# A change to a kernel

A Trainium2 kernel in raw Bass. Each change is traced through the code before it is run; then its result is given, and at the end why.

## The inputs

The reference program's inputs, by name, type and shape:

~~~text
x: float32 [16, 64, 256]
ctx_2048: float32 [16, 64, 256]
g_xattn: float32 [1]
g_ffn: float32 [1]
L0_xattn_ln_w: float32 [256]
L0_xattn_ln_b: float32 [256]
L0_xattn_wq: float32 [2048, 256]
L0_xattn_wq_scale: float32 []
L0_xattn_q_in_scale: float32 [256]
L0_xattn_wqx: float32 [2048, 256]
L0_xattn_wqx_scale: float32 []
L0_xattn_qx_in_scale: float32 [256]
L0_xattn_wk: float32 [1024, 256]
L0_xattn_wk_scale: float32 []
L0_xattn_k_in_scale: float32 [256]
L0_xattn_wv: float32 [1024, 256]
L0_xattn_wv_scale: float32 []
L0_xattn_v_in_scale: float32 [256]
L0_xattn_w_kv_x: float32 [2048, 256]
L0_xattn_qln_w: float32 [128]
L0_xattn_qln_b: float32 [128]
L0_xattn_kln_w: float32 [128]
L0_xattn_kln_b: float32 [128]
L0_xattn_qxln_w: float32 [128]
L0_xattn_qxln_b: float32 [128]
L0_xattn_kxln_w: float32 [128]
L0_xattn_kxln_b: float32 [128]
L0_xattn_wproj: float32 [256, 4096]
L0_xattn_proj_w_scale: float32 []
L0_xattn_proj_in_scale: float32 []
L0_xattn_proj_smooth: float32 [4096]
L0_ffn_router_w: float32 [16, 256]
L0_ffn_router_bias: float32 [16]
L0_ffn_Wu: float32 [16, 256, 128]
L0_ffn_Wg: float32 [16, 256, 128]
L0_ffn_Wd: float32 [16, 128, 256]
L0_ffn_Su: float32 [1, 256, 256]
L0_ffn_Sg: float32 [1, 256, 256]
L0_ffn_Sd: float32 [1, 256, 256]
~~~

## The kernel

This version passes the check below. Parts that the changes do not touch are left out, as marked.

~~~python
from contextlib import ExitStack
import numpy as np
import concourse.bass as bass
from concourse import mybir
F32 = mybir.dt.float32
F16 = mybir.dt.float16
BF16 = mybir.dt.bfloat16
U16 = mybir.dt.uint16
U32 = mybir.dt.uint32
ALU = mybir.AluOpType
ACT = mybir.ActivationFunctionType
AX = mybir.AxisListType
P = 128
NB, S, H = 16, 64, 256
TOK = NB * S
NT = TOK // P
HC = H // P
D = 128
NH, G = 16, 8
NE, TOPK, FE = 16, 2, 128
NSH = 2
NX = NE + NSH
EPS = 1e-5
FP8_MAX = 448.0
SCORE_SCALE = 1.0 / float(np.sqrt(D))
WKV_SCALE = 64.0
NROWV = 2 * NE + 8 + 2
CAP = TOK
SLOTS = NE * CAP
NBLK = 31
NPAIR = (NBLK + 1) // 2
ROW = H + 1
WE = 3 * H
TOPG = [(0, 6), (6, 7), (7, 8)]
POSG = [(0, 6), (6, 8)]
HOME = 7
ROWG = [(0, 6), (6, 7), (7, 8)]
FIRST = 6
NUNIT = NT + NPAIR
COL = {}
# ... lines 41 to 47 left out
NCOL = _n
BANKS = [("k", 0), ("q", 0), ("q", 1), ("v", 0),
# ... lines 50 to 52 left out
XORDER = ("k", "q", "v", "qx")
FOLDS = [(kind, b, c) for group in (BANKS[0:4], BANKS[4:8], BANKS[8:12], BANKS[12:16])
         for kind, b in group for c in range(2)]
NFOLD = len(FOLDS) // 4
BY_POOL = [5, 7, 9, 11]
ON_PE = [0]
for _kind, _b, _c in FOLDS:
    ON_PE.append(ON_PE[-1] + (_kind != "vx"))
def ge(eng, sem, value):
    if isinstance(value, int) and value <= 0:
        return
    eng.wait_ge(sem, value)
def live(n, back):
    return not isinstance(n, int) or 0 <= n - back < 4 * NT
def shared_tile(u):
    return u if u < FIRST else u - NPAIR if u >= FIRST + NPAIR else None
def parts(s):
    return range(min(2, NBLK - 2 * s))
def parts_of(u):
    return range(2) if shared_tile(u) is not None else parts(u - FIRST)
def landed(s):
    return 16 * sum(len(parts(r)) for r in range(s % 3, s + 1, 3))
def run_steps(eng, step, between={}):
    for c in range(4):
        step(0, c)
    between.get(4, lambda: None)()
    with eng.Fori(1, NT - 1) as t:
        for c in range(4):
            step(t, c)
    for n in range(4 * (NT - 1), 4 * NT):
        between.get(n, lambda: None)()
        step(n // 4, n % 4)
def build(nc, x, cols, rowc, ident, cen, tri, slot, ctxT, wkvN, wqN, wkN, wvN, wqxN, wpT, rwT, wffn, out):
    ctx = ExitStack()
    with ctx:
        def sb(name, shape, dt):
            return ctx.enter_context(nc.sbuf_tensor(name, shape, dt))
        def bank(name):
            return ctx.enter_context(nc.psum_tensor(name, [P, 512], F32))
        def sem(name):
            return ctx.enter_context(nc.semaphore(name))
        NU = 4
        NHT = NT // 2
        XW = 4 * HC * P
# ... lines 97 to 102 left out
        wide_ps = [score_ps, out_ps]
        xs = sb("xs", [P, NT * H], F32)
        colv = sb("colv", [P, NCOL], F32)
        rowv = sb("rowv", [P, NROWV], F32)
# ... lines 107 to 112 left out
        NW = {"k": G * D, "q": NH * D, "v": G * D, "qx": NH * D}
# ... lines 114 to 155 left out
        NLH = 12
# ... lines 157 to 169 left out
        th = sb("th", [P, 2], F32)
        gate = sb("gate", [P, 3], F32)
        tst = sb("tst", [P, NT, 6], F32)
        tmv = sb("tmv", [P, NT, 2], F32)
# ... lines 174 to 177 left out
        def carve(n):
            at[0] += n
            assert at[0] <= 22528
            return room[:, at[0] - n:at[0]]
        wall = carve(NX * WE)
        zrow_late = carve((NT - HOME) * TOPK * ROW).rearrange("p (t k r) -> p t k r", k=TOPK, r=ROW)
        zrow_first = wkv_stage[:, 0:HOME * TOPK * ROW].rearrange("p (t k r) -> p t k r", k=TOPK, r=ROW)
        zrow = [zrow_first, zrow_late]
        sil = [carve(256) for _ in range(2)]
        hid = [carve(256) for _ in range(2)]
        zTb = [carve(512).rearrange("p (b c t) -> p b c t", b=2, c=HC) for _ in range(2)]
        zb = [carve(2 * ROW).rearrange("p (b r) -> p b r", b=2) for _ in range(3)]
        yb = [carve(512).rearrange("p (b d) -> p b d", b=2) for _ in range(3)]
        logits = carve(NT * NE).rearrange("p (t e) -> p t e", t=NT)
        biased = carve(NT * NE).rearrange("p (t e) -> p t e", t=NT)
        expd = carve(NT * NE).rearrange("p (t e) -> p t e", t=NT)
        onehot = carve(NT * TOPK * NE).rearrange("p (t k e) -> p t k e", t=NT, k=TOPK)
        picked = carve(NT * TOPK * NE).rearrange("p (t k e) -> p t k e", t=NT, k=TOPK)
        square = carve(NE * NE).rearrange("p (e f) -> p e f", f=NE)
        zT = xT
        wup = [qT[:, i, :, :].rearrange("p h t -> p (h t)").rearrange("p (b o) -> p b o", b=2) for i in range(2)]
        yg = wp[:, :, :].rearrange("p h o -> p (h o)").bitcast(F32).rearrange("p (t k d) -> p t k d", t=NT, k=TOPK)
        rws = sb("rws", [P, HC, NE], F32)
        trif = sb("trif", [P, P], F32)
        trih = sb("trih", [P, P], F16)
        oneh = sb("oneh", [P, P], F16)
        slots = sb("slots", [P, NT * TOPK], U32)
        fill = sb("fill", [P, ROW], F32)
        chosen = sb("chosen", [P, NT, NE], F16)
        m8 = sb("m8", [P, NT, 8], F32)
        i8 = sb("i8", [P, NT, 8], U32)
        i8f = sb("i8f", [P, NT, 8], F32)
        rmax = sb("rmax", [P, NT], F32)
        rsum = sb("rsum", [P, NT], F32)
        etop = sb("etop", [P, NT, TOPK], F32)
        rank = sb("rank", [P, NT, TOPK], F32)
        coef = sb("coef", [P, NT, TOPK], F32)
        pos = sb("pos", [P, NT, TOPK], U32)
        count = sb("count", [P, NE], F32)
        nblk = sb("nblk", [P, NE], F32)
        lastb = sb("lastb", [P, NE], F32)
        below = sb("below", [P, 2, NE], F32)
        upto = sb("upto", [P, NE, NE], F16)
        bnum = sb("bnum", [P, 4], F32)
        bbase = sb("bbase", [P, 2], U32)
        bslot = sb("bslot", [P, NBLK], U32)
        zbuf = nc.dram_tensor("zbuf", [SLOTS + P, ROW], F32).ap()
        ybuf = nc.dram_tensor("ybuf", [TOPK * TOK, H], F32).ap()
        def fold_bank(j):
            if j >= NFOLD or j in (4, 5):
                return pv_ps[j % 2]
            return (headT_ps, probT_ps)[j % 2]
        def next_folds(n, i):
            if not isinstance(n, int) or n >= 3:
                return range(0)
            return range(NFOLD * (n + 1) + 2 * i, NFOLD * (n + 1) + 2 * i + 2)
        def low_on(engine, j):
            return len([i for i in range(j + 1) if (i in BY_POOL) == (engine == "pool")])
        fold_full = [reg1[:, 0:512], reg1[:, 512:1024]]
        def late_folds(n):
            return range(4, NFOLD) if isinstance(n, int) and n == 0 else range(0)
        def fold_source(j):
            kind, b, c = FOLDS[j]
            o = slice(512 * b, 512 * b + 512)
            if kind == "vx":
                return vx_st[:, c, o], WKV_SCALE, [w[:, c, G * D + 512 * b:G * D + 512 * b + 512] for w in (wkvh, wkvl)]
            if kind == "kx":
                return fold_bank(j)[:, :], WKV_SCALE, [w[:, c, o] for w in (wkvh, wkvl)]
            return fold_bank(j)[:, :], col("in_" + kind, c), [w[kind][:, c, o] for w in (whi, wlo)]
        def col(name, c=0):
            a = COL[name][0] + c
            return colv[:, a:a + 1]
# ... lines 250 to 318 left out
        z_done = sem("z_done")
        z_evac = sem("z_evac")
        logit_done = sem("logit_done")
        rows_done = sem("rows_done")
        rstat_done = sem("rstat_done")
        scale_done = sem("scale_done")
        twin_done = sem("twin_done")
        index_done = sem("index_done")
        rexp_in = sem("rexp_in")
        rexp_done = sem("rexp_done")
        mask_done = sem("mask_done")
        rank_done = sem("rank_done")
        pos_done = sem("pos_done")
        scattered = sem("scattered")
        table_done = sem("table_done")
        zb_ld = [sem(f"zb_ld{i}") for i in range(3)]
        idx_done = sem("idx_done")
        zbT_done = sem("zbT_done")
        zbT_evac = sem("zbT_evac")
        up_done = sem("up_done")
        silu_done = sem("silu_done")
        hid_done = sem("hid_done")
        down_done = sem("down_done")
        we_done = sem("we_done")
        out_done = sem("out_done")
        y_out = [sem(f"y_out{i}") for i in range(3)]
        yg_ld = [sem(f"yg_ld{t}") for t in range(NT)]
        y_ready = sem("y_ready")
        stored = sem("stored")
        up_ps = [proj_ps[0], headT_ps]
        down_ps = [score_ps, pv_ps[0]]
        zbT_ps = [out_ps, pv_ps[1]]
        route_ps = proj_ps[1][:, 0:NT * NE].rearrange("p (t e) -> p t e", e=NE)
        count_ps = proj_ps[1][:, NT * NE:(NT + 1) * NE]
        ZBANKS = [(proj_ps[0], 0, 2), (proj_ps[1], 2, 4), (proj_ps[0], 4, 6), (proj_ps[0], 6, 7), (out_ps, 7, 8)]
        def row_of(t, k):
            return zrow[0][:, t, k, :] if t < HOME else zrow[1][:, t - HOME, k, :]
        def logits_of(t0, t1):
            return route_ps[:, t0:t1, :] if t1 < NT else out_ps[:, H:H + NE].unsqueeze(1)
        block = ctx.enter_context(nc.Block())
        @block.sync
        def _(sp):
            for half in range(2):
                sp.dma_start(xs[:, half * NHT * H:(half + 1) * NHT * H].rearrange("p (t d) -> p t d", t=NHT),
                             x[half * NHT * P:(half + 1) * NHT * P, :].rearrange("(t p) d -> p t d", p=P))\
                  .then_inc(ld_x[half], 16)
            sp.wait_ge(ld_w["k"], 16)
            sp.dma_start(ctx_st.rearrange("p (c t) -> p c t", c=HC),
                         ctxT.rearrange("(c p) t -> p c t", p=P)).then_inc(ld_ctx, 16)
            sp.wait_ge(ld_w["q"], 16)
            sp.dma_start(wkv_st, wkvN).then_inc(ld_wkv, 16)
            sp.wait_ge(ld_wp, 16)
            sp.wait_ge(fill_ready, 1)
            sp.dma_start(zbuf.rearrange("(r p) w -> p r w", p=P),
                         fill[:, :].unsqueeze(1).to_broadcast([P, SLOTS // P + 1, ROW])).then_inc(fill_done, 16)
            sp.wait_ge(proj_done, 4 * NU * NT)
            for i in range(5):
                part = slice(0, NSH * WE) if i == 0 else slice((4 * i - 2) * WE, (4 * i + 2) * WE)
                sp.dma_start(wall[:, part], wffn[:, part]).then_inc(ld_we[i], 16)
            sp.wait_ge(table_done, 1)
            base = [sp.value_load(bbase[j:j + 1, 0:1], min_val=0, max_val=SLOTS) for j in range(2)]
            sp.wait_ge(fill_done, 16)
            sp.wait_ge(scattered, 16 * NT * TOPK)
            for s in range(NPAIR):
                if s >= 3:
                    sp.wait_ge(zbT_done, s - 2)
                    sp.wait_ge(idx_done, s - 2)
                for b in (range(1) if s == 0 else parts(s)):
                    sp.dma_start(zb[s % 3][:, b, :], zbuf[bass.ds(base[b], P), :]).then_inc(zb_ld[s % 3], 16)
                base = [sp.value_load(bbase[j:j + 1, 0:1], min_val=0, max_val=SLOTS)
                        for j in range(2 * s + 2, min(2 * s + 4, NBLK))]
            for i in range(3):
                sp.wait_ge(y_out[i], landed(max(range(i, NPAIR, 3))))
            yrows = ybuf.rearrange("(k t p) d -> t p k d", k=TOPK, t=NT)
            for t in range(NT):
                sp.dma_start(yg[:, t, :, :], yrows[t]).then_inc(yg_ld[t], 16)
            for t in range(NT):
                sp.wait_ge(y_ready, t + 1)
                sp.dma_start(out[t * P:(t + 1) * P, :], xs[:, t * H:(t + 1) * H]).then_inc(stored, 16)
            sp.wait_ge(stored, 16 * NT)
        @block.gpsimd
        def _(gp):
            for k, w in (("k", wkN), ("q", wqN), ("v", wvN), ("qx", wqxN)):
                gp.dma_start(wraw[k].rearrange("p h i -> p (h i)"), w).then_inc(ld_w[k], 16)
            def load_output_weights():
                gp.wait_ge(ld_wkv, 16)
                gp.dma_start(wp[:, :, :], wpT.rearrange("(h p) o -> p h o", p=P)).then_inc(ld_wp, 16)
            def inputs_over_scale(T):
                gp.wait_ge(xT_evac, 4)
                ge(gp, xgrid_done, T)
                gp.tensor_tensor(xin[:, :].rearrange("p (j c t) -> p j c t", j=4, c=HC),
                                 xT[:, :, bass.ds(T * P, P)].unsqueeze(1).to_broadcast([P, 4, HC, P]),
                                 sinv[:, :].rearrange("p (j c) -> p j c", j=4).unsqueeze(3)
                                 .to_broadcast([P, 4, HC, P]), ALU.mult).then_inc(xin_done, 1)
            for i, j in enumerate(BY_POOL):
                _, _, (high, low) = fold_source(j)
# ... lines 415 to 419 left out
            def context_halves():
                gp.wait_ge(ld_ctx, 16)
                high = ctxh[:, :, :].rearrange("p c t -> p (c t)")
                gp.tensor_copy(high, ctx_st).then_inc(ctx_hi, 1)
                gp.wait_ge(ctx_hi, 1)
                gp.tensor_tensor(ctxl[:, :, :].rearrange("p c t -> p (c t)"), ctx_st, high, ALU.subtract)\
                  .then_inc(ctx_ready, 1)
            def chained(sem, ins, count):
                ins.then_inc(sem, 1)
                gp.wait_ge(sem, count)
            xin16 = xin[:, :].bitcast(F16)
            def inputs_big(T):
                gp.wait_ge(xmag_done, T + 1)
                gp.tensor_tensor(xin16, xin[:, :], xm[:, :], ALU.add).then_inc(xbig_done, 1)
            def inputs_grid(T):
                gp.wait_ge(xbig_done, T + 1)
                gp.tensor_tensor(xq[:, bass.ds(T * XW, XW)], xin16, xm[:, :], ALU.subtract).then_inc(xgrid_done, 1)
            def variance(n, x):
                gp.wait_ge(bn_done, n + 1)
                ge(gp, coef_done, n)
                gp.tensor_tensor(va[:, :], st[:, :, 2], epsc[:, x, :], ALU.add).then_inc(var_done, 1)
                gp.wait_ge(var_done, n + 1)
                gp.tensor_tensor(vw[:, :], va[:, :], newt[:, 0, :], ALU.mult).then_inc(achain, 1)
            def coefficients(n):
                gp.wait_ge(achain, n + 1)
                gp.wait_ge(root_done, n + 1)
                chained(nchain, gp.tensor_tensor(nw[:, 0, :], vw[:, :], r0[:, :], ALU.mult), 3 * n + 1)
                chained(nchain, gp.tensor_tensor(nw[:, 1, :], nw[:, 0, :], r0[:, :], ALU.mult), 3 * n + 2)
                chained(nchain, gp.tensor_tensor(nw[:, 0, :], nw[:, 1, :], newt[:, 1, :], ALU.add), 3 * n + 3)
                ge(gp, norm0_done, n)
                ge(gp, norm1_done, n)
                ge(gp, norm2_done, n)
                gp.tensor_tensor(cw[:, :], nw[:, 0, :], r0[:, :], ALU.mult).then_inc(coef_done, 1)
            def norm_bank(n, c, i):
                r = raw[c % 2][i].rearrange("p (h d) -> p h d", d=D)
                gp.wait_ge(coef_done, n + 1)
                gp.tensor_tensor(r, r, cw[:, 4 * i:4 * i + 4].unsqueeze(2).to_broadcast([P, 4, D]), ALU.mult)\
                  .then_inc((norm0_done, norm1_done, norm2_done)[i], 1)
            def normalise(w, s):
                gp.wait_ge(rinv_done, w + 1)
                ge(gp, probT_done, w - 1)
                gp.tensor_tensor(probn[s].rearrange("p (g t) -> p g t", t=S),
                                 prob[s].rearrange("p (g t) -> p g t", t=S),
                                 rinv[:, s, :].unsqueeze(2).to_broadcast([P, 8, S]),
                                 ALU.mult).then_inc(probn_done, 1)
            def step(t, c):
# ... lines 466 to 484 left out
            def twin_rows(t0, t1):
                gp.wait_ge(rows_done, t1)
                gp.tensor_copy(zrow[0][:, t0:t1, 1, 0:H], zrow[0][:, t0:t1, 0, 0:H]).then_inc(twin_done, 1)
            def scatter(g):
                gp.wait_ge(fill_done, 16)
                gp.wait_ge(index_done, g + 1)
                gp.wait_ge(twin_done, 2 + g)
                gp.wait_ge(pos_done, g + 1)
                for t in range(*POSG[g]):
                    for k in range(TOPK):
                        gp.indirect_dma_start(zbuf, bass.IndirectOffsetOnAxis(pos[:, t, k:k + 1], 0),
                                              row_of(t, k), None).then_inc(scattered, 16)
            last = NU * NT
            run_steps(gp, step)
            twin_rows(0, 6)
            normalise(last - 2, 0)
            def round_values(w, u):
                gp.wait_ge(mag_done, w + 1)
                gp.tensor_tensor(ys[:, :], yv[:, :], ym[:, :], ALU.add).then_inc(big_done, 1)
                gp.wait_ge(big_done, w + 1)
                gp.wait_ge(op_done, w - 1)
                gp.tensor_tensor(catq[u % 2], ys[:, :], ym[:, :], ALU.subtract).then_inc(catq_done, 1)
            round_values(last - 3, 1)
            twin_rows(6, 7)
            normalise(last - 1, 1)
            scatter(0)
            scatter(1)
            for s in range(NPAIR):
                gp.wait_ge(out_done, FIRST + s + 1)
                gp.wait_ge(idx_done, s + 1)
                for b in parts(s):
                    gp.indirect_dma_start(ybuf, bass.IndirectOffsetOnAxis(bslot[:, 2 * s + b:2 * s + b + 1], 0),
                                          yb[s % 3][:, b, :], None, bounds_check=TOPK * TOK - 1,
                                          oob_is_err=False).then_inc(y_out[s % 3], 16)
        @block.scalar
        def _(act):
            act.dma_start(colv[:, :], cols).then_inc(ld_cols, 16)
            act.dma_start(idf[:, :], ident).then_inc(ld_small, 16)
            act.dma_start(cenf[:, :], cen).then_inc(ld_small, 16)
            act.dma_start(rowv[:, :], rowc).then_inc(ld_route, 16)
            act.dma_start(trif[:, :], tri).then_inc(ld_route, 16)
            act.dma_start(slots[:, :], slot).then_inc(ld_route, 16)
            act.dma_start(rws[:, :, :], rwT.rearrange("(c p) e -> p c e", p=P)).then_inc(ld_route, 16)
            act.wait_ge(ld_cols, 16)
            a = COL["g_x"][0]
            act.activation(th[:, :], colv[:, a:a + 2], ACT.Tanh).then_inc(tanh_done, 1)
            act.preload_act_table_set("natural_log_exp_and_others")
            def root(n, src, mid, dst):
                act.wait_ge(ln_in, n + 1)
                act.activation(mid, src, ACT.Ln).then_inc(ln_mid, 1)
                act.wait_ge(ln_mid, n + 1)
                act.activation(dst, mid, ACT.Exp, scale=-0.5).then_inc(ln_root, 1)
            act.wait_ge(ld_small, 32)
            act.activation(cenb[:, :], cenf[:, :], ACT.Copy)
            act.activation(idb0[:, :], idf[:, :], ACT.Copy).then_inc(cen_done, 1)
            act.wait_ge(prep_done, 1)
            root(0, tw[:, 0, :], tw[:, 1, :], tw[:, 2, :])
            def fold_high(j):
                if FOLDS[j][0] == "vx":
                    act.wait_ge(ld_wkv, 16)
                else:
                    act.wait_ge(fold_done, ON_PE[j + 1])
                src, scale, (dst, _) = fold_source(j)
                if j in BY_POOL:
                    i = BY_POOL.index(j)
                    ge(act, fold_pool, i - 1)
                    dst = fold_full[i % 2]
                act.activation(dst, src, ACT.Copy, scale=scale).then_inc(fold_hi, 1)
            for j in range(2):
                fold_high(j)
            act.wait_ge(xT0_done, 1)
            for c in range(HC):
                act.activation(xT[:, c, 0:P], proj_ps[1][:, c * P:(c + 1) * P], ACT.Identity,
                               scale=col("lnw", c), bias=col("lnb", c)).then_inc(xT0_evac, 1)
            def inputs_out(half):
                o = P if half == 0 else 0
                for c in range(HC):
                    act.wait_ge(xT_done, HC * half + c + 1)
                    act.activation(xT[:, c, half * 512 + o:half * 512 + 512], wide_ps[c][:, o:512], ACT.Identity,
                                   scale=col("lnw", c), bias=col("lnb", c)).then_inc(xT_evac, 1)
            inputs_out(0)
            for j in range(2, 4):
                fold_high(j)
            def evacuate(n, c, i):
                act.wait_ge(proj_done, 4 * n + i + 1)
                ge(act, headT_done, 3 * (n - 2) + i + 1)
                act.activation(raw[c % 2][i], proj_ps[i % 2][:, :], ACT.Copy).then_inc(proj_evac, 1)
            def values_out(t, c):
                n = NU * t + c
                act.wait_ge(proj_done, 4 * n + 4)
                ge(act, pv_done, n - 3)
                scale = col("s_v") if c < 2 else 1.0 / WKV_SCALE
                act.activation(vv[:, c, :], proj_ps[1][:, :], ACT.Copy, scale=scale).then_inc(v_full, 1)
            def roots(n):
                act.wait_ge(var_done, n + 1)
                act.activation(vl[:, :], va[:, :], ACT.Ln).then_inc(log_done, 1)
                act.wait_ge(log_done, n + 1)
                act.activation(r0[:, :], vl[:, :], ACT.Exp, scale=-0.5).then_inc(root_done, 1)
            def norm_bank0(n, c):
                act.wait_ge(coef_done, n + 1)
                for h in range(4):
                    r = raw[c % 2][0][:, h * D:(h + 1) * D]
                    ins = act.activation(r, r, ACT.Copy, scale=cw[:, h:h + 1])
                ins.then_inc(norm0_done, 1)
            def heads_out(n, c, i):
                kind, b = BANKS[4 * c + i]
# ... lines 591 to 599 left out
                act.activation(dst, ps[:, :].rearrange("p (h t) -> p h t", h=4), ACT.Identity,
                               scale=col(kind + "w"), bias=col(kind + "b")).then_inc(headT_evac, 1)
            def expo(w, s):
                act.wait_ge(sub_done, w + 1)
                act.activation(prob[s], prob[s], ACT.Exp, scale=SCORE_SCALE).then_inc(exp_done, 1)
            def prob_copy(w, s):
                act.wait_ge(probT_done, w + 1)
                ge(act, pv_done, w - 1)
                act.activation(probT[s], probT_ps[:, :], ACT.Copy).then_inc(prob_out, 1)
            def step(t, c):
                n, before = NU * t + c, (c - 1) % NU
# ... lines 611 to 653 left out
            def z_out(i):
                ps, t0, t1 = ZBANKS[i]
                act.wait_ge(z_done, i + 1)
                act.activation(zT[:, :, t0 * P:t1 * P].rearrange("p c (t o) -> p c t o", o=P),
                               ps[:, 0:(t1 - t0) * HC * P].rearrange("p (t c o) -> p c t o", c=HC, o=P),
                               ACT.Copy).then_inc(z_evac, 1)
            def router_exp():
                act.wait_ge(rexp_in, 1)
                act.activation(expd[:, :, :], expd[:, :, :], ACT.Exp).then_inc(rexp_done, 1)
            def row_root(g):
                r = slice(*ROWG[g])
                root(1 + g, tw[:, 0, r], tw[:, 1, r], tw[:, 2, r])
            def rows_out(t):
                act.wait_ge(scale_done, 1 if t < ROWG[0][1] else 2)
                act.activation(row_of(t, 0)[:, 0:H], xs[:, t * H:(t + 1) * H], ACT.Identity, scale=tw[:, 2, t:t + 1],
                               bias=tn[:, 1, t:t + 1]).then_inc(rows_done, 1)
            def late_twins():
                act.wait_ge(rows_done, NT)
                act.activation(zrow[1][:, :, 1, 0:H], zrow[1][:, :, 0, 0:H], ACT.Copy).then_inc(twin_done, 1)
            def unit_silu(u):
                act.wait_ge(up_done, u + 1)
                ge(act, hid_done, u - 1)
                w = len(parts_of(u))
                act.activation(sil[u % 2].rearrange("p (b f) -> p b f", b=2)[:, 0:w, :],
                               up_ps[u % 2][:, :].rearrange("p (b m f) -> p b m f", b=2, m=2)[:, 0:w, 0, :],
                               ACT.Silu).then_inc(silu_done, 1)
            def block_rows(s):
                act.wait_ge(zbT_done, s + 1)
                ge(act, up_done, FIRST + s - 1)
                w = len(parts(s)) * HC * P
                act.activation(zTb[s % 2].rearrange("p b c t -> p (b c t)")[:, 0:w], zbT_ps[s % 2][:, 0:w],
                               ACT.Copy).then_inc(zbT_evac, 1)
            def block_weights(s):
                base = [NSH * WE + act.value_load(bbase[j:j + 1, 1:2], min_val=0, max_val=(NE - 1) * WE)
                        for j in range(2 * s, min(2 * s + 2, NBLK))]
                ge(act, up_done, FIRST + s - 1)
                for b in parts(s):
                    ins = act.activation(wup[s % 2][:, b, :], wall[:, bass.ds(base[b], 2 * H)], ACT.Copy)
                ins.then_inc(we_done, 1)
            last = NU * NT
            run_steps(act, step, {last - 3: lambda: row_root(0),
# ... lines 695 to 711 left out
            prob_copy(last - 1, 1)
            unit_silu(1)
            act.preload_act_table_set("natural_log_exp_and_others")
            row_root(2)
            act.preload_act_table_set("silu_and_others")
            z_out(4)
            late_twins()
            for u in range(2, FIRST):
                unit_silu(u)
            act.wait_ge(table_done, 1)
            second = act.value_load(bbase[1:2, 0:1], min_val=0, max_val=SLOTS)
            act.preload_act_table_set("natural_log_exp_and_others")
            router_exp()
            act.preload_act_table_set("silu_and_others")
            act.wait_ge(fill_done, 16)
            act.wait_ge(scattered, 16 * NT * TOPK)
            act.dma_start(zb[0][:, 1, :], zbuf[bass.ds(second, P), :]).then_inc(zb_ld[0], 16)
            for i in range(1, 5):
                act.wait_ge(ld_we[i], 16)
            for i in range(2):
                block_weights(i)
                block_rows(i)
            for u in range(FIRST, NUNIT):
                unit_silu(u)
                if u - FIRST + 2 < NPAIR:
                    block_weights(u - FIRST + 2)
                    block_rows(u - FIRST + 2)
        @block.tensor
        def _(pe):
            def fold(j):
                kind, b, c = FOLDS[j]
                if kind == "vx":
                    return
                before = None if j < 2 or j in (4, 5) else j - 4 if 6 <= j < 10 else j - 2
                if before in BY_POOL:
                    pe.wait_ge(fold_hi, before + 1)
                elif before is not None:
                    ge(pe, fold_lo, low_on("dve", before))
                pe.wait_ge(ld_wkv if kind == "kx" else ld_w[kind], 16)
                m = cenf if kind == "kx" else idb0 if kind == "v" else cenb
                for h in range(4):
                    mm = pe.matmul(fold_bank(j)[:, h * D:(h + 1) * D],
                                   wraw[kind][:, 4 * b + h, c * P:c * P + P], m[:, :], start=True, stop=True)
                mm.then_inc(fold_done, 1)
            pe.wait_ge(ld_small, 32)
            pe.wait_ge(cen_done, 1)
            for j in range(2):
                fold(j)
            pe.wait_ge(xn_done, 1)
            for c in range(HC):
                mm = pe.transpose(proj_ps[1][:, c * P:(c + 1) * P], xn[:, c * P:c * P + P], idf[:, :])
            mm.then_inc(xT0_done, 1)
            def input_transposes(half):
                pe.wait_ge(xn_done, half + 2)
                if half == 1:
                    pe.wait_ge(xT_evac, HC)
                for c in range(HC):
                    for j in range(1 - half, NHT):
                        t = NHT * half + j
                        mm = pe.transpose(wide_ps[c][:, j * P:(j + 1) * P],
                                          xn[:, t * H + c * P:t * H + c * P + P], idf[:, :])
                    mm.then_inc(xT_done, 1)
# ... lines 774 to 822 left out
            def scores(w, s):
                pe.wait_ge(headT_evac, 3 * w + 3)
                ge(pe, sub_done, w)
                for g in range(4):
                    for b in range(2):
                        mm = pe.matmul(score_ps[:, (2 * g + b) * S:(2 * g + b + 1) * S], qT[:, s, 2 * g + b, :],
                                       kT[:, s, g, b * S:(b + 1) * S], start=True, stop=True)
                mm.then_inc(score_done, 1)
            def prob_transposes(w, s):
                pe.wait_ge(probn_done, w + 1)
                ge(pe, prob_out, w)
                for g in range(4):
                    mm = pe.transpose(probT_ps[:, g * P:(g + 1) * P], probn[s][:, g * P:(g + 1) * P], idf[:, :])
                mm.then_inc(probT_done, 1)
# ... lines 837 to 849 left out
            def output(w, u, tile):
                pe.wait_ge(catq_done, w + 1)
                if u == 0:
                    ge(pe, res_done, tile)
                for h in range(8):
                    mm = pe.matmul(out_ps[:, 0:H], catq[u % 2][:, h * P:(h + 1) * P], wp[:, 8 * u + h, :],
                                   start=(u == 0 and h == 0), stop=(u == NU - 1 and h == 7))
                mm.then_inc(op_done, 1)
# ... lines 858 to 884 left out
            def ranks(g):
# ... lines 886 to 889 left out
                for t in range(t1 - 1):
                    j = max(t + 1, t0)
                    mm = pe.matmul(route_ps[:, j:t1, :], oneh[:, :],
                                   chosen[:, t:t + 1, :].to_broadcast([P, t1 - j, NE]), start=False, stop=False,
                                   skip_group_check=True)
                if t1 == NT:
# ... lines 896 to 944 left out
            def unit_up(u, z, w):
                ge(pe, hid_done, u - 1)
                for b in parts_of(u):
                    for m in range(2):
                        o = (2 * b + m) * P
                        for c in range(HC):
                            mm = pe.matmul(up_ps[u % 2][:, o:o + P], w(b, c, m), z(b, c),
                                           start=(c == 0), stop=(c == HC - 1))
                mm.then_inc(up_done, 1)
# ... lines 954 to 989 left out
            def offsets(s):
                return [NSH * WE + pe.value_load(bbase[j:j + 1, 1:2], min_val=0, max_val=(NE - 1) * WE)
                        for j in range(2 * s, min(2 * s + 2, NBLK))]
            def block_up(u):
                s = u - FIRST
                pe.wait_ge(zbT_evac, s + 1)
                pe.wait_ge(we_done, s + 1)
                unit_up(u, lambda b, c: zTb[s % 2][:, b, c, :],
                        lambda b, c, m: wup[s % 2][:, b, (2 * c + m) * P:(2 * c + m + 1) * P])
# ... lines 999 to 1057 left out
        def _(ve):
            links = [0]
            def link(ins):
                links[0] += 1
                ins.then_inc(dchain, 1)
                ve.wait_ge(dchain, links[0])
            def newton(r, v, a, b):
                link(ve.tensor_tensor(a, v, r, ALU.mult))
                link(ve.tensor_tensor(b, a, r, ALU.mult))
                link(ve.tensor_scalar(a, b, -0.5, 1.5, ALU.mult, ALU.add))
                link(ve.tensor_tensor(r, r, a, ALU.mult))
            def row_stats(t0, t1, loads=None):
                for t in range(t0, t1):
                    if loads and t % NHT == 0:
                        ve.wait_ge(loads[t // NHT], 16)
                    ins = ve.bn_stats(tst[:, t, :], xs[:, t * H:(t + 1) * H])
                link(ins)
                for t in range(t0, t1):
                    ins = ve.bn_aggr(tmv[:, t, :], tst[:, t, :])
                link(ins)
# ... lines 1078 to 1099 left out
            var, mean = tmv[:, :, 1], tmv[:, :, 0]
            ve.tensor_scalar(tw[:, 0, :], var, 1.0 + EPS, EPS * EPS, ALU.mult, ALU.add).then_inc(ln_in, 1)
            ve.wait_ge(ln_root, 1)
            newton(tw[:, 2, :], tw[:, 0, :], tw[:, 4, :], tw[:, 5, :])
            link(ve.scalar_tensor_tensor(tn[:, 1, :], mean, -1.0, tw[:, 2, :], ALU.mult, ALU.mult))
            def rows_normal(t0, t1):
                for t in range(t0, t1):
                    ins = ve.tensor_scalar(xn[:, t * H:(t + 1) * H], xs[:, t * H:(t + 1) * H],
                                           tw[:, 2, t:t + 1], tn[:, 1, t:t + 1], ALU.mult, ALU.add)
                ins.then_inc(xn_done, 1)
            rows_normal(0, 1)
            rows_normal(1, NHT)
            def fold_low(j):
                if j in BY_POOL:
                    return
                ve.wait_ge(fold_hi, j + 1)
                src, scale, (high, low) = fold_source(j)
                ve.scalar_tensor_tensor(low, src, scale, high, ALU.mult, ALU.subtract).then_inc(fold_lo, 1)
            for j in range(2):
                fold_low(j)
            def to_grid(y, q, sems, n, wait_free=None, by_pool=False):
# ... lines 1121 to 1129 left out
                ve.wait_ge(mag, n + 1)
                ve.tensor_tensor(ys[:, :], y, ym[:, :], ALU.add).then_inc(big, 1)
                ve.wait_ge(big, n + 1)
                if wait_free:
                    wait_free()
                ve.tensor_tensor(q, ys[:, :], ym[:, :], ALU.subtract).then_inc(grid, 1)
            def inputs_magnitude(T):
                ve.wait_ge(xin_done, T + 1)
                ve.tensor_scalar(xin[:, :], xin[:, :], FP8_MAX, -FP8_MAX, ALU.min, ALU.max).then_inc(xclip_done, 1)
                ve.wait_ge(xclip_done, T + 1)
                ve.tensor_scalar(xm[:, :].bitcast(U16), xin[:, :].bitcast(U16), 0x7FFF, None,
                                 ALU.bitwise_and).then_inc(xabs_done, 1)
                ve.wait_ge(xabs_done, T + 1)
                ve.tensor_scalar(xm[:, :], xm[:, :].bitcast(BF16), 128.0, 3.0, ALU.mult, ALU.max).then_inc(xmag_done, 1)
            in3 = xin[:, :].rearrange("p (j c t) -> p j c t", j=4, c=HC)
            ve.wait_ge(xT0_evac, HC)
            ve.tensor_tensor(in3, xT[:, :, 0:P].unsqueeze(1).to_broadcast([P, 4, HC, P]),
                             sinv[:, :].rearrange("p (j c) -> p j c", j=4).unsqueeze(3)
                             .to_broadcast([P, 4, HC, P]), ALU.mult).then_inc(xin_done, 1)
            inputs_magnitude(0)
            ve.wait_ge(xmag_done, 1)
            ve.tensor_tensor(ys[:, :], xin[:, :], xm[:, :], ALU.add).then_inc(xbig_done, 1)
            ve.wait_ge(xbig_done, 1)
            ve.tensor_tensor(xq[:, 0:XW], ys[:, :], xm[:, :], ALU.subtract).then_inc(xgrid_done, 1)
# ... lines 1154 to 1156 left out
            def stats(n, c, i):
                ve.wait_ge(proj_evac, 3 * n + i + 1)
                for h in range(0, 4, 2):
                    ins = ve.bn_stats(st[:, 4 * i + h:4 * i + h + 2, :].rearrange("p h s -> p (h s)"),
                                      raw[c % 2][i][:, h * D:(h + 2) * D].rearrange("p (h d) -> p d h", d=D))
                if i == 2:
                    ins.then_inc(bn_done, 1)
            def softmax_in(w, s):
                s3 = score_ps[:, :].rearrange("p (g t) -> p g t", t=S)
                ve.wait_ge(score_done, w + 1)
                ve.tensor_reduce(mx[:, :], s3, AX.X, ALU.max).then_inc(max_done, 1)
                ve.wait_ge(max_done, w + 1)
                ge(ve, probn_done, w - 1)
                ve.tensor_tensor(prob[s].rearrange("p (g t) -> p g t", t=S), s3,
                                 mx[:, :].unsqueeze(2).to_broadcast([P, 8, S]),
                                 ALU.subtract).then_inc(sub_done, 1)
            def softmax_sum(w, s):
                ve.wait_ge(exp_done, w + 1)
                ve.tensor_reduce(sm[:, :], prob[s].rearrange("p (g t) -> p g t", t=S), AX.X,
                                 ALU.add).then_inc(sum_done, 1)
                ve.wait_ge(sum_done, w + 1)
                ve.reciprocal(rinv[:, s, :], sm[:, :]).then_inc(rinv_done, 1)
            def over_smooth(w, u, y=yv):
                ve.wait_ge(pv_done, w + 1)
                y3 = y[:, :].rearrange("p (h t) -> p h t", t=P)
                for b in range(2):
                    ins = ve.tensor_tensor(y3[:, :, b * S:(b + 1) * S],
                                           pv_ps[b][:, :].rearrange("p (h t) -> p h t", t=S),
                                           smi[:, 8 * u:8 * u + 8].unsqueeze(2).to_broadcast([P, 8, S]),
                                           ALU.mult)
                ins.then_inc(y_done, 1)
            def quantise(w, u, y=yv, by_pool=False):
                ve.wait_ge(y_done, w + 1)
                if isinstance(w, int) and w == NU * NT - 2:
                    ve.wait_ge(catq_done, w)
                to_grid(y[:, :], catq[u % 2], (clip_done, abs_done, mag_done, big_done, catq_done), w,
                        lambda: ge(ve, op_done, w - 1), by_pool)
            def residual(t):
                ve.wait_ge(op_done, NU * (t + 1))
                xt = xs[:, bass.ds(t * H, H)]
                ve.scalar_tensor_tensor(xt, out_ps[:, 0:H], gate[:, 2:3], xt, ALU.mult, ALU.add)\
                  .then_inc(res_done, 1)
                ve.wait_ge(res_done, t + 1)
                ve.bn_stats(tst[:, bass.ds(t, 1), :].rearrange("p a b -> p (a b)"), xt).then_inc(rstat_done, 1)
            def step(t, c):
                n, before = NU * t + c, (c - 1) % NU
# ... lines 1203 to 1234 left out
            def route_constants():
                ve.wait_ge(ld_route, 64)
                ve.tensor_copy(trih[:, :], trif[:, :])
                ve.tensor_scalar(fill[:, H:ROW].bitcast(U32), slots[:, 0:1], float(TOPK * TOK), None,
                                 ALU.add).then_inc(fill_ready, 1)
                link(ve.tensor_tensor(upto[:, :, :], iota.unsqueeze(1).to_broadcast([P, NE, NE]),
                                      iota.unsqueeze(2).to_broadcast([P, NE, NE]), ALU.is_le))
            def rows_in(g):
                t0, t1 = ROWG[g]
                ve.wait_ge(rstat_done, t1)
                for t in range(t0, t1):
                    ins = ve.bn_aggr(tmv[:, t, :], tst[:, t, :])
                link(ins)
                ve.tensor_scalar(tw[:, 0, t0:t1], var[:, t0:t1], EPS, None, ALU.add).then_inc(ln_in, 1)
            def rows_scale(g):
                r = slice(*ROWG[g])
                ve.wait_ge(ln_root, 2 + g)
                newton(tw[:, 2, r], tw[:, 0, r], tw[:, 4, r], tw[:, 5, r])
                ve.scalar_tensor_tensor(tn[:, 1, r], mean[:, r], -1.0, tw[:, 2, r], ALU.mult, ALU.mult)\
                  .then_inc(scale_done, 1)
            def index_words(g):
                t0, t1 = ((0, HOME), (HOME, NT))[g]
                ve.tensor_copy(zrow[g][:, :, :, H:ROW].bitcast(U32),
                               slots[:, TOPK * t0:TOPK * t1].rearrange("p (t k a) -> p t k a", k=TOPK, a=1))\
                  .then_inc(index_done, 1)
            def late_rows():
                ve.wait_ge(scale_done, 3)
                for t in range(HOME, NT):
                    ve.tensor_scalar(row_of(t, 0)[:, 0:H], xs[:, t * H:(t + 1) * H],
                                     tw[:, 2, t:t + 1], tn[:, 1, t:t + 1], ALU.mult, ALU.add).then_inc(rows_done, 1)
            def route_best(g):
                t0, t1 = TOPG[g]
                r = slice(t0, t1)
                ve.wait_ge(logit_done, g + 1)
                link(ve.tensor_copy(logits[:, r, :], logits_of(t0, t1)))
                link(ve.tensor_tensor(biased[:, r, :], logits[:, r, :],
                                      rowv[:, 0:NE].unsqueeze(1).to_broadcast([P, t1 - t0, NE]), ALU.add))
                for t in range(t0, t1):
                    ins = ve.max(m8[:, t, :], biased[:, t, :])
                link(ins)
            def route_choice(g):
                t0, t1 = TOPG[g]
                r, wide = slice(t0, t1), [P, t1 - t0, TOPK, NE]
                for t in range(t0, t1):
                    ins = ve.max_index(i8[:, t, :], m8[:, t, :], biased[:, t, :])
                link(ins)
                link(ve.tensor_copy(i8f[:, r, :], i8[:, r, :]))
                link(ve.tensor_tensor(onehot[:, r, :, :], iota.unsqueeze(1).unsqueeze(1).to_broadcast(wide),
                                      i8f[:, r, 0:TOPK].unsqueeze(3).to_broadcast(wide), ALU.is_equal))
                ve.tensor_tensor(chosen[:, r, :], onehot[:, r, 0, :], onehot[:, r, 1, :], ALU.add).then_inc(mask_done, 1)
            def route_shift():
                link(ve.tensor_reduce(rmax[:, :], logits[:, :, :], AX.X, ALU.max))
                ve.tensor_tensor(expd[:, :, :], logits[:, :, :], rmax[:, :].unsqueeze(2).to_broadcast([P, NT, NE]),
                                 ALU.subtract).then_inc(rexp_in, 1)
            def route_weights():
                wide = [P, NT, TOPK, NE]
                ve.wait_ge(rexp_done, 1)
                link(ve.tensor_tensor(picked[:, :, :, :], onehot[:, :, :, :],
                                      expd[:, :, :].unsqueeze(2).to_broadcast(wide), ALU.mult))
                link(ve.tensor_reduce(etop[:, :, :], picked[:, :, :, :], AX.X, ALU.add))
                link(ve.tensor_reduce(rsum[:, :], etop[:, :, :], AX.X, ALU.add))
                link(ve.reciprocal(rsum[:, :], rsum[:, :]))
                link(ve.scalar_tensor_tensor(coef[:, :, :], etop[:, :, :], gate[:, 1:2],
                                             rsum[:, :].unsqueeze(2).to_broadcast([P, NT, TOPK]),
                                             ALU.mult, ALU.mult))
            def route_pos(g):
                t0, t1 = POSG[g]
                r, wide = slice(t0, t1), [P, t1 - t0, TOPK, NE]
                ve.wait_ge(rank_done, g + 1)
                link(ve.tensor_tensor(picked[:, r, :, :], onehot[:, r, :, :],
                                      route_ps[:, r, :].unsqueeze(2).to_broadcast(wide), ALU.mult))
                link(ve.tensor_reduce(rank[:, r, :], picked[:, r, :, :], AX.X, ALU.add))
                if t1 == NT:
                    link(ve.tensor_copy(count[:, :], count_ps))
                ve.scalar_tensor_tensor(pos[:, r, :], i8f[:, r, 0:TOPK], float(CAP),
                                        rank[:, r, :], ALU.mult, ALU.add).then_inc(pos_done, 1)
            def block_table():
                few = square.rearrange("p e f -> p (e f)")[:, 0:8 * NE].rearrange("p (e b) -> p e b", b=8)
                link(ve.tensor_tensor(few, count[:, :].unsqueeze(2).to_broadcast([P, NE, 8]),
                                      full.unsqueeze(1).to_broadcast([P, NE, 8]), ALU.is_gt))
                link(ve.tensor_reduce(nblk[:, :], few, AX.X, ALU.add))
                link(ve.tensor_tensor(square, upto[:, :, :], nblk[:, :].unsqueeze(1).to_broadcast([P, NE, NE]), ALU.mult))
                link(ve.tensor_reduce(lastb[:, :], square, AX.X, ALU.add))
                ve.tensor_scalar(below[:, 0, :], lastb[:, :], block_no, None, ALU.is_le)
                link(ve.scalar_tensor_tensor(below[:, 1, :], lastb[:, :], block_no, nblk[:, :], ALU.is_le, ALU.mult))
                link(ve.tensor_reduce(bnum[:, 0:2], below[:, :, :], AX.X, ALU.add))
                link(ve.tensor_scalar(bnum[:, 2:3], bnum[:, 1:2], -float(P), block_row, ALU.mult, ALU.add))
                link(ve.scalar_tensor_tensor(bnum[:, 3:4], bnum[:, 0:1], float(CAP), bnum[:, 2:3], ALU.mult, ALU.add))
                ve.tensor_scalar(bbase[:, 1:2], bnum[:, 0:1], float(NE - 1), float(WE), ALU.min, ALU.mult)
                ve.tensor_scalar(bbase[:, 0:1], bnum[:, 3:4], float(SLOTS), None, ALU.min).then_inc(table_done, 1)
            def unit_hidden(u):
                m = up_ps[u % 2][:, :].rearrange("p (b m f) -> p b m f", b=2, m=2)
                q, h = [a[u % 2].rearrange("p (b f) -> p b f", b=2) for a in (sil, hid)]
                ve.wait_ge(silu_done, u + 1)
                ge(ve, down_done, u - 1)
                w = len(parts_of(u))
                ve.tensor_tensor(h[:, 0:w, :], m[:, 0:w, 1, :], q[:, 0:w, :], ALU.mult).then_inc(hid_done, 1)
            def row_places(s):
                w = len(parts(s))
                ve.wait_ge(zb_ld[s % 3], landed(s))
                ve.tensor_copy(bslot[:, 2 * s:2 * s + w].unsqueeze(2), zb[s % 3][:, 0:w, H:ROW].bitcast(U32))\
                  .then_inc(idx_done, 1)
            def unit_out(u):
                ve.wait_ge(down_done, u + 1)
                t = shared_tile(u)
                if t is not None:
                    xt = xs[:, t * H:(t + 1) * H]
                    ve.scalar_tensor_tensor(xt, down_ps[u % 2][:, 0:H], gate[:, 1:2], xt, ALU.mult, ALU.add)\
                      .then_inc(out_done, 1)
                    return
                s = u - FIRST
                if s >= 3:
                    ve.wait_ge(y_out[s % 3], 32 * (s // 3))
                w = len(parts(s)) * H
                ve.tensor_copy(yb[s % 3].rearrange("p b d -> p (b d)")[:, 0:w], down_ps[u % 2][:, 0:w])\
                  .then_inc(out_done, 1)
            last = NU * NT
            run_steps(ve, step, {
# ... lines 1353 to 1368 left out
            ve.wait_ge(xgrid_done, NT)
            over_smooth(last - 1, 3, xin)
            quantise(last - 2, 2)
            quantise(last - 1, 3, xin)
            route_best(1)
            route_choice(1)
            residual(NT - 1)
            rows_in(2)
            unit_hidden(0)
            rows_scale(2)
            late_rows()
            index_words(1)
            unit_hidden(1)
            route_best(2)
            route_choice(2)
            unit_out(0)
            unit_hidden(2)
            route_pos(1)
            unit_out(1)
            block_table()
            route_shift()
            unit_hidden(3)
            for u in range(4, FIRST):
                unit_out(u - 2)
                unit_hidden(u)
            unit_out(FIRST - 2)
            route_weights()
            unit_hidden(FIRST)
            unit_out(FIRST - 1)
            end = FIRST + NPAIR
            row_places(0)
            row_places(1)
            for u in range(FIRST + 1, end - 1):
                unit_out(u - 1)
                unit_hidden(u)
                row_places(u - FIRST + 1)
            unit_hidden(end - 1)
            unit_out(end - 2)
            unit_out(end - 1)
            for u in range(end, NUNIT):
                unit_hidden(u)
            for u in range(end, NUNIT):
                unit_out(u)
            for t in range(NT):
                xt = xs[:, t * H:(t + 1) * H]
                ve.wait_ge(yg_ld[t], 16)
                for k in range(TOPK):
                    ins = ve.scalar_tensor_tensor(xt, yg[:, t, k, :], coef[:, t, k:k + 1], xt, ALU.mult, ALU.add)
                    if k == 0:
                        link(ins)
                ins.then_inc(y_ready, 1)
def kernel(**inputs):
    import concourse.bacc as bacc
    from concourse.bass_utils import run_bass_kernel_spmd as run
    v = {k: np.asarray(a) for k, a in inputs.items()}
    at = {k[len("L0_xattn_"):]: a for k, a in v.items() if k.startswith("L0_xattn_")}
    ff = {k[len("L0_ffn_"):]: a for k, a in v.items() if k.startswith("L0_ffn_")}
    def per_row(a):
        return np.ascontiguousarray(a.reshape(-1, P).T)
    def by_head(w):
        return w.reshape(-1, D, H).transpose(1, 0, 2).reshape(D, -1)
    def by_chunk(w):
        return w.reshape(HC, P, -1).transpose(1, 0, 2).reshape(P, -1)
    def everywhere(a):
        return np.broadcast_to(a.reshape(1, 1), (P, 1))
    cols = np.concatenate(
        [per_row(at[k]) for k in ("ln_w", "ln_b", "k_in_scale", "q_in_scale", "v_in_scale", "qx_in_scale",
                                  "qln_w", "kln_w", "qxln_w", "kxln_w", "qln_b", "kln_b", "qxln_b", "kxln_b",
                                  "proj_smooth")]
        + [everywhere(a) for a in (at["wq_scale"], at["wk_scale"], at["wqx_scale"], at["wv_scale"],
                                   at["proj_w_scale"], at["proj_in_scale"], v["g_xattn"], v["g_ffn"])], axis=1)
    rowc = np.concatenate([ff["router_bias"], np.arange(NE), P * np.arange(8)]).astype(np.float32)
    rowc = np.concatenate([np.broadcast_to(rowc[None, :], (P, NROWV - 2)),
                           np.arange(P, dtype=np.float32)[:, None], P * np.arange(P, dtype=np.float32)[:, None]], axis=1)
    tk = np.arange(NT * TOPK)
    slot = (tk % TOPK * TOK + tk // TOPK * P)[None, :] + np.arange(P)[:, None]
    def experts(we, ws):
        a = np.concatenate([ws[0].reshape(H, NSH, FE).transpose(1, 0, 2), we], axis=0)
        return a.reshape(NX, HC, P, FE).transpose(0, 2, 1, 3)
    wud = np.stack([experts(ff["Wu"], ff["Su"]), experts(ff["Wg"], ff["Sg"])], axis=3).reshape(NX, P, 2 * H)
    wffn = np.concatenate([wud, np.concatenate([ff["Sd"][0].reshape(NSH, FE, H), ff["Wd"]], axis=0)], axis=2)
    wffn = wffn.transpose(1, 0, 2).reshape(P, NX * WE)
    arrays = {
        "x": v["x"].reshape(TOK, H), "cols": cols, "rowc": rowc, "ident": np.eye(P, dtype=np.float32),
        "cen": np.eye(P, dtype=np.float32) - np.float32(1.0 / D),
        "tri": np.triu(np.ones((P, P), np.float32), 1), "slot": slot.astype(np.uint32),
        "ctxT": v["ctx_2048"].reshape(TOK, H).T,
        "wkvN": np.concatenate([by_head(at["w_kv_x"][:G * D]), by_chunk(at["w_kv_x"][G * D:].T)], axis=1),
        "wqN": by_head(at["wq"]), "wkN": by_head(at["wk"]), "wvN": by_head(at["wv"]),
        "wqxN": by_head(at["wqx"]), "wpT": at["wproj"].T, "rwT": ff["router_w"].T, "wffn": wffn,
    }
    nc = bacc.Bacc("TRN2", target_bir_lowering=False, num_devices=1)
    feed, args = {}, []
    for name, a in arrays.items():
        a = np.ascontiguousarray(a)
        feed["in_" + name] = a
        args.append(nc.dram_tensor("in_" + name, a.shape, mybir.dt.from_np(a.dtype), kind="ExternalInput").ap())
    args.append(nc.dram_tensor("out_y", (TOK, H), F32, kind="ExternalOutput").ap())
    build(nc, *args)
    r = run(nc, [feed], core_ids=[0])
    return r.results[0]["out_y"].reshape(NB, S, H)
~~~

## The check

Each version is built for the chip and then run in the instruction-level simulator with its race detector on. The run must end, and the outputs must be finite and agree with the reference within bounds. A version can fail by a data race, a semaphore race, a deadlock, NaN or inf, wrong values, a read of memory that it has not written, or a refusal by the build. The simulator fills memory that was never written with NaN and refuses most reads of bytes that still belong to an earlier tile. The race detector takes semaphore waits and drains, with what follows from them, as order. Queue order serves between TensorE's matmuls and transposes, except in the row-tile case below; on another engine it does not order a compute instruction's write after an earlier compute instruction's read, whatever the distance. It also counts as data races, when nothing orders them, two engines on one PSUM bank and 32-partition quadrant, reads included; two matmuls from different row tiles of one tiling mode into one bank and quadrant; and two Pool instructions in which different Q7 cores both read or both write the same 16 partitions, the cores being counted from each operand's start partition. A wait on an engine's compute instruction covers its earlier compute instructions. Most reads of SBUF or PSUM bytes last written under another tensor's name are refused, padding included.

## Change 1, to the kernel above

~~~diff
--- before.py
+++ after.py
@@ -212,6 +212,7 @@
         etop = sb("etop", [P, NT, TOPK], F32)
         rank = sb("rank", [P, NT, TOPK], F32)
         coef = sb("coef", [P, NT, TOPK], F32)
+        coef_act = sb("coef_act", [P, NT], F32)
         pos = sb("pos", [P, NT, TOPK], U32)
         count = sb("count", [P, NE], F32)
         nblk = sb("nblk", [P, NE], F32)
@@ -343,6 +344,9 @@
         out_done = sem("out_done")
         y_out = [sem(f"y_out{i}") for i in range(3)]
         yg_ld = [sem(f"yg_ld{t}") for t in range(NT)]
+        weights_done = sem("weights_done")
+        first_done = sem("first_done")
+        second_in = sem("second_in")
         y_ready = sem("y_ready")
         stored = sem("stored")
         up_ps = [proj_ps[0], headT_ps]
@@ -516,6 +520,11 @@
                     gp.indirect_dma_start(ybuf, bass.IndirectOffsetOnAxis(bslot[:, 2 * s + b:2 * s + b + 1], 0),
                                           yb[s % 3][:, b, :], None, bounds_check=TOPK * TOK - 1,
                                           oob_is_err=False).then_inc(y_out[s % 3], 16)
+            for t in range(NT):
+                xt = xs[:, t * H:(t + 1) * H]
+                gp.wait_ge(first_done, t + 1)
+                gp.wait_ge(second_in, t + 1)
+                gp.tensor_tensor(xt, xt, yg[:, t, 0, :], ALU.add).then_inc(y_ready, 1)
         @block.scalar
         def _(act):
             act.dma_start(colv[:, :], cols).then_inc(ld_cols, 16)
@@ -736,6 +745,11 @@
                 if u - FIRST + 2 < NPAIR:
                     block_weights(u - FIRST + 2)
                     block_rows(u - FIRST + 2)
+            act.wait_ge(weights_done, 1)
+            for t in range(NT):
+                act.wait_ge(yg_ld[t], 16)
+                act.activation(yg[:, t, 0, :], yg[:, t, 0, :], ACT.Copy, scale=coef_act[:, t:t + 1])\
+                   .then_inc(first_done, 1)
         @block.tensor
         def _(pe):
             def fold(j):
@@ -1393,6 +1407,7 @@
                 unit_hidden(u)
             unit_out(FIRST - 2)
             route_weights()
+            ve.tensor_copy(coef_act[:, :], coef[:, :, 0]).then_inc(weights_done, 1)
             unit_hidden(FIRST)
             unit_out(FIRST - 1)
             end = FIRST + NPAIR
@@ -1412,11 +1427,8 @@
             for t in range(NT):
                 xt = xs[:, t * H:(t + 1) * H]
                 ve.wait_ge(yg_ld[t], 16)
-                for k in range(TOPK):
-                    ins = ve.scalar_tensor_tensor(xt, yg[:, t, k, :], coef[:, t, k:k + 1], xt, ALU.mult, ALU.add)
-                    if k == 0:
-                        link(ins)
-                ins.then_inc(y_ready, 1)
+                ve.scalar_tensor_tensor(xt, yg[:, t, 1, :], coef[:, t, 1:2], xt, ALU.mult, ALU.add)\
+                  .then_inc(second_in, 1)
 def kernel(**inputs):
     import concourse.bacc as bacc
     from concourse.bass_utils import run_bass_kernel_spmd as run
~~~

### Trace

1. The diff, hunk by hunk.
 - New SBUF tensor `coef_act` [P, NT] F32, 8 columns, 32 bytes per partition.
 - Three new semaphores: `weights_done`, `first_done`, `second_in`.
 - Pool, after its scatter loop: for each t, waits on `first_done` and `second_in` at t+1, then `xt = xt + yg[:, t, 0, :]`, incrementing `y_ready`.
 - Scalar, after the unit loop: waits `weights_done` 1, then for each t waits `yg_ld[t]` 16 and scales `yg[:, t, 0, :]` in place by `coef_act[:, t:t+1]`, incrementing `first_done`.
 - Vector, after `route_weights()`: copies `coef[:, :, 0]` into `coef_act`, incrementing `weights_done`.
 - Vector tail: one `scalar_tensor_tensor` per t (k = 1) into `xt`, incrementing `second_in`. The k = 0 operation, its `link` and the old `y_ready` increment go.

2. Is `coef` complete when the copy reads it? The last line of `route_weights` is `link(ve.scalar_tensor_tensor(coef[:, :, :], ...))`. `link` increments `dchain` and waits for that count on the Vector queue. The copy follows at once, so the same-engine read after write is ordered by a semaphore, as the Trainium skill requires in its Vector engine page. All eight columns of `coef_act` are written: `coef[:, :, 0]` has shape [P, 8].

3. Does Scalar see `coef_act`? `act.wait_ge(weights_done, 1)` precedes the loop, and one instruction increments `weights_done`, once. Scale as a [P, 1] F32 SBUF operand is already the form of `scale=cw[:, h:h + 1]`. No later line writes `coef_act`, so no write follows the reads.

4. Could the Scalar wait deadlock? It stands after all of `unit_silu(u)` up to NUNIT. Vector's `weights_done` increment comes before `unit_hidden(FIRST)`, needing `rexp_done` from `router_exp()`, which Scalar issues before its unit loop. At Scalar's last `unit_silu(NUNIT-1)`, u = 23, `ge(act, hid_done, 22)` has already passed, which needs Vector well past the copy. The wait is therefore satisfied on arrival.

5. The load of `yg`. SP waits `y_out[i]` for i = 0, 1, 2, then issues `yg[:, t, :, :]` on `yg_ld[t]`. Those `y_out` increments come from Pool's scatter loop, which precedes the new Pool loop in Pool's queue. SP's loads therefore need nothing from the added Pool code. SP's later `sp.wait_ge(y_ready, t + 1)` needs Pool t, which needs Scalar t and Vector t, each needing `yg_ld[t]`; all eight loads are issued before the first `y_ready` wait. No cycle appears.

6. Do Scalar's in-place writes race with the load? Each waits `yg_ld[t]` at 16, one DMA per semaphore, so the full increment means landed data. Vector reads `yg[:, t, 1, :]`, Scalar reads and writes `yg[:, t, 0, :]`. With `"p (t k d) -> p t k d"` the two are 256 disjoint F32 columns each. `yg` lies over `wp`, whose matmul readers ended long before; the existing load already overwrote it under the same name. The name question: `yg` is a bitcast view of `wp`, and the new writes and reads use that same view, so nothing is under another tensor's name.

7. In-place activation with exact overlap: `act.activation(r, r, ACT.Copy, scale=cw[:, h:h + 1])` is the same form. For Copy and the active table set: the last preload is `silu_and_others`, under which `block_rows` and `block_weights` already run `ACT.Copy`. The Trainium skill's ScalarE page places copy in every set.

8. Now `xt`. Vector writes `xs` tile t by the shared-expert `unit_out` for units 0 to 5 and 22, 23: `shared_tile(22) = 22 - 16 = 6`, and 23 gives 7. These increment `out_done`. Then the tail operation for tile t reads and writes the same `xt`. Is the write by `unit_out` ordered before that read? For t = 0 to 5 the earlier `out_done` reaches Pool's wait, and thence the `y_out` loads, through `gp.wait_ge(out_done, FIRST + s + 1)`: at s = 15 this is 22. `out_done` 22 covers units 0 to 21. Pool's scatters then feed `y_out`, SP waits them, loads, and `yg_ld[t]` comes back to Vector. So tiles 0 to 5 are ordered before the tail.

9. Tiles 6 and 7 are written by `unit_out(22)` and `unit_out(23)`, after unit 21. Does anything order them before the tail operations on tiles 6 and 7? Their `out_done` counts 23 and 24 are waited on by no printed line on Vector or Pool. In the old code the first operation on tile 6 came after operations on tiles 0 to 5 with `link(ins)` after each k = 0. The link at t = 0 increments `dchain` on an instruction issued after `unit_out(23)`, and Vector waits for it. A wait on an engine's compute instruction covers its earlier compute instructions, so that link ordered `unit_out(22)` and `unit_out(23)` before tiles 6 and 7. The removed `link` carried that order.

10. What replaces it in the new tail? Vector's tail issues `ve.wait_ge(yg_ld[t], 16)` and the operation, nothing else. `yg_ld[6]` descends from `y_out`, from scatters gated by `out_done` 22, and from SP. Could that chain include `out_done` 24? `y_out` totals come from pairs 0 to 15 only; `unit_out(21)` is the last of these. Vector's own later waits before the tail include `silu_done` 24 (`unit_hidden`), `down_done` 23 and 24 (`unit_out`), all before the writes. SP's `y_ready` waits do not return to Vector. No wait after `unit_out(22)` covers it.

11. Could `unit_out(23)` wait for `unit_out(22)`? Its `ve.wait_ge(down_done, 24)` reaches TensorE. `unit_down` is left out; it may wait on `out_done` for a bank's reuse, with u - 2 the natural distance for `down_ps[u % 2]`: unit 23 would need unit 21 there. That could not cover unit 23's own write in any case, since unit 23 is the last.

12. So tile 7: `unit_out(23)` writes `xs` columns 1792 to 2047; the tail at t = 7 reads and rewrites them on Vector. Between them stand seven Vector operations and `yg_ld` waits. Does queue order serve? By the check, the race detector takes semaphore waits and drains as order, and only TensorE gets queue order. The Vector engine page says the DRAIN is a start-to-start gap and not a visibility fence, though one intervening op removed the stale read when measured. The detector's stated order is still missing for a read after write on one engine.

13. The remaining places. Pool's add: `first_done` t+1 covers Scalar's write of tile t, `second_in` t+1 covers Vector's write of `xt`, and both counts have single-engine in-order incrementers. Operands are SBUF F32, legal for Pool. `y_ready` then rises only on Pool, and SP stores after it. The wait on `second_in` t+1 would cover `unit_out` for Pool, but not for Vector's own access. Values agree: c0·y0 + (c1·y1 + x), up to rounding order.

14. Forecast: the fault met first is the unordered pair on `xs` tiles 6 and 7, between `unit_out(22)`/`unit_out(23)` and the new k = 1 operation, since the removed `link(ins)` was the only printed wait that ordered them. A data race is expected on every schedule; deadlock, space and legality show nothing.

Verdict before the run: it fails with a data race (chance of passing: 12 in 100).

### Result

The version failed with a data race.

~~~text
RaceCondition: Single-core race (core 0)
READ(xs) without proper synchronization with prior op WRITE(xs) which is DVE instruction #812, but this READ is only synchronized with DVE instructions through #811.
Prior Instruction I-5687 : DVE TensorScalarPtr wait:S[down_done]>=23 out=[dt.float32@xs_set+1536:[[2048, 128], [1, 256]]] in=[dt.float32@score_ps_set:[[512, 128], [1, 256]], dt.float32@gate_set+1:[[3, 128], [1, 1]], dt.float32@xs_set+1536:[[2048, 128], [1, 256]]] op0=AluOpType.mult reverse0=False op1=AluOpType.add reverse1=False apply_transpose=False is_tensor_scalar_addr=False is_scalar_tensor_tensor=True is_tensor_tensor_scan=False negate_second_output=False  update:S[out_done]++1
Current Instruction I-5703 : DVE TensorScalarPtr wait:S[yg_ld6]>=16 out=[dt.float32@xs_set+1536:[[2048, 128], [1, 256]]] in=[dt.float32@wp_sb_set+3328:[[4096, 128], [1, 256]], dt.float32@coef_set+13:[[16, 128], [1, 1]], dt.float32@xs_set+1536:[[2048, 128], [1, 256]]] op0=AluOpType.mult reverse0=False op1=AluOpType.add reverse1=False apply_transpose=False is_tensor_scalar_addr=False is_scalar_tensor_tensor=True is_tensor_tensor_scan=False negate_second_output=False  update:S[second_in]++1
Prior Instruction Traceback:
  File 
~~~

## Trying a fix

Steps 9 and 14 found this fault. I-5687 is `unit_out(22)`, DVE #812, writing `xs` from column 1536, 6 x 256; I-5703 is the k = 1 operation on tile 6. Tile 7 has the same slip, so Vector must wait for `out_done` at `NUNIT`, 24.

~~~diff
--- before.py
+++ after.py
@@ -1425,4 +1425,5 @@
             for u in range(end, NUNIT):
                 unit_out(u)
+            ve.wait_ge(out_done, NUNIT)
             for t in range(NT):
                 xt = xs[:, t * H:(t + 1) * H]
~~~

Each of the 24 units increments `out_done` once, on Vector, and all 24 `unit_out` calls stand before the new wait. It can therefore be met, and it covers the writes of tiles 6 and 7. No memory is added. The remaining risk is a second race hidden by this one in the Scalar and Pool tail; their `yg_ld`, `weights_done`, `first_done` and `second_in` waits appear complete, and the changed rounding order should stay within bounds. Chance of passing: 91 in 100.

The patched version passed the check.

The pass confirms that the added wait removes the race; the patched version was not run on a chip. It cures the fault. A wait on a semaphore other than `out_done` could serve too. Standing before the loop, it also holds the operations on tiles 0 to 5, which step 8 shows as ordered already, as the removed `link(ins)` held the operations after its own. Tile 7's part was never tested alone.

## Why change 1 failed

The deciding rule, that only TensorE gets queue order for such a read, comes from the check. Before the change the t = 0 `link(ins)` came after both writes, and its `dchain` wait covered them. The Trainium skill's Vector engine page also says the DRAIN does not make such a read safe, but that one intervening DVE op removed the staleness measured. Here `unit_out(23)` and six tail operations intervene, so a chip would likely be unharmed (not run).

The trace in hindsight. The forecast was right, by the true cause; step 9 decided it.

Step 10 is false in saying that the waits on `down_done` 23 and 24 are "all before the writes": the wait for 24 belongs to `unit_out(23)` and stands after the write of tile 6 by `unit_out(22)`. It still does not cover that write.

Step 11 guessed at the left-out `unit_down`; the message shows that no wait there covers the write of tile 6. The message settles step 12's doubt for the detector: intervening operations gave no order. It names tile 6; tile 7 stays unreported, and the patched version covers both.

To carry over. When a completion wait is removed from a loop on an engine other than TensorE, check which earlier accesses of that engine it also covered, and whether the waits that remain reach the last of those that a later access conflicts with.
